# A change to a kernel

A Trainium2 kernel in raw Bass. Each change is traced through the code before it is run; then its result is given, and at the end why.

## The inputs

From the reference program:

~~~python
kernel_name = 'mk_flamingo_gated_d2_seqx_r8_11a623'
~~~

The reference program's inputs, by name, type and shape:

~~~text
x: float32 [16, 128, 128]
ctx_1024: float32 [16, 128, 128]
g_xattn: float32 [2]
g_ffn: float32 [2]
L0_xattn_Wq: float32 [128, 128]
L0_xattn_bq: float32 [128]
L0_xattn_Wk: float32 [128, 128]
L0_xattn_bk: float32 [128]
L0_xattn_Wv: float32 [128, 128]
L0_xattn_bv: float32 [128]
L0_xattn_Wo: float32 [128, 128]
L0_xattn_bo: float32 [128]
L0_ffn_router_w: float32 [128, 8]
L0_ffn_router_b: float32 [8]
L0_ffn_w1: float32 [8, 128, 1024]
L0_ffn_w2: float32 [8, 512, 128]
L1_xattn_w_q: float32 [128, 128]
L1_xattn_w_k: float32 [128, 128]
L1_xattn_w_v: float32 [128, 128]
L1_xattn_w_o: float32 [128, 128]
L1_ffn_W1: float32 [8, 128, 512]
L1_ffn_b1: float32 [8, 512]
L1_ffn_W2: float32 [8, 512, 128]
L1_ffn_b2: float32 [8, 128]
~~~

## The kernel

This version passes the check below. Parts that the changes do not touch are left out, as marked.

~~~python
import numpy as np
import concourse.bass as bass
from concourse import mybir
from contextlib import ExitStack
class Chain:
    def __init__(self, eng, sem):
        self.eng, self.sem, self.k = eng, sem, 0
    def link(self, ins):
        ins.then_inc(self.sem, 1)
        self.k += 1
        self.eng.wait_ge(self.sem, self.k)
def wait(eng, sem, count):
    if count > 0:
        eng.wait_ge(sem, count)
FFN = (512, 512)
def build(nc, A, out):
# ... lines 17 to 19 left out
    NB, T, D = A["x"].shape
    H, HD = 16, 8
    NE = A["rw"].shape[1]
# ... lines 23 to 25 left out
    G, GB = 4, NB // 4
    GT = GB * T
    NTOK = NB * T
    KD = NTOK // T - 1
    K = NE + KD
    KP = K + 1
    TT = NTOK // T
# ... lines 33 to 36 left out
    RW = 2 * R
# ... lines 38 to 41 left out
    ROUND = 1.5 * 2.0 ** 23
    MIDDLE = (T - 1) / 2
# ... lines 44 to 46 left out
    ROWS = 5
    ONES = 1.0019378662109375
# ... lines 49 to 55 stand in the diff
    def sem(name):
        return ctx.enter_context(nc.semaphore(name))
    def bc(ap, at, n):
        shape = list(ap.shape)
        return ap.unsqueeze(at).broadcast_to(shape[:at] + [n] + shape[at:])
    def scratch(name, shape, dt=f32):
        return nc.dram_tensor(name, shape, dt, kind="Internal").ap()
    with ctx:
# ... lines 64 to 68 left out
        b2pair_d = scratch("b2pair_d", (NE, D))
        bank = [ctx.enter_context(nc.psum_tensor(f"bank{i}", [128, 512], f32)) for i in range(4)]
        pairA = ctx.enter_context(nc.psum_tensor("pairA", [128, 2, 512], f32))
        pairB = ctx.enter_context(nc.psum_tensor("pairB", [128, 2, 512], f32))
# ... lines 73 to 75 left out
        mTp = bank[0].bitcast(bf16)[0:PARTS * HU, 0:T]
        ident = sb("ident", [128, 128])
# ... lines 78 to 84 stand in the diff
        iota_p = sb("iota_p", [128, T])
        iota_pb = sb("iota_pb", [128, T], bf16)
        place_b = sb("place_b", [128, NB], bf16)
        part = sb("part", [128, 1])
        spare = sb("spare", [128, KP])
# ... lines 90 to 96 stand in the diff
        wq0, wk0, wv0, wo0 = (sb(n, [128, 128]) for n in ("wq0", "wk0", "wv0", "wo0"))
        wq1, wk1, wv1, wo1 = (sb(n, [128, 128]) for n in ("wq1", "wk1", "wv1", "wo1"))
        bqk = sb("bqk", [1, 2, 128])
        bo_row = sb("bo_row", [1, 128])
        bv_col = sb("bv_col", [128, 1])
        rw = sb("rw", [128, NE])
        rb = sb("rb", [128, NE])
        len_row = sb("len_row", [1, 128])
# ... lines 105 to 107 left out
        xn = sb("xn", [128, NB, D])
        ctx_s = sb("ctx_s", [128, NB, D])
        big = sb("big", [128, NB, 128])
        ctxT = sb("ctxT", [128, NTOK])
        vals = sb("vals", [128, NB, D])
        vpad = sb("vpad", [128, 2, H // 2, 2, 3 * VW])
        qs = sb("qs", [128, 2, H, 2 * T], bf16)
        ks = sb("ks", [96, 2, H, 2 * T], bf16)
# ... lines 116 to 126 left out
        rl = sb("rl", [128, H])
        an = sb("an", [128, D])
        anT = sb("anT", [128, T])
        identb = sb("identb", [128, 128], bf16)
# ... lines 131 to 137 stand in the diff
        sm = sb("sm", [NB, 5, HD])
        band = sb("band", [NB, 2 * T])
        wvo = sb("wvo", [128, 128])
        bvo = sb("bvo", [128, 128])
# ... lines 142 to 148 stand in the diff
        oh = sb("oh", [128, NB, NE])
        ohb = sb("ohb", [128, NB + 1, NE], bf16)
        r16 = sb("r16", [128, 8, NB])
# ... lines 152 to 158 left out
        ohk = sb("ohk", [128, NB, 3, KP], bf16)
# ... lines 160 to 163 left out
        inv = sb("inv", [128, 4, KP])
        inv_i = sb("inv_i", [128, 2, KP], i32)
# ... lines 166 to 183 left out
        S = {}
        def s(name):
            if name not in S:
                S[name] = sem("s_" + name)
            return S[name]
        PE, DV, AC, SP, PO = [], [], [], [], []
        ch = {}
        def chain(eng, name):
            if name not in ch:
                ch[name] = Chain(eng, s("chain_" + name))
            return ch[name]
        BY_DVE, BY_POOL = (0, 1), (2, 3)
        MEAN, RSTD, NMR = (lnv[:, k, :] for k in (6, 3, 7))
        def stats(eng, b):
            return eng.bn_stats(st[:, b, :].rearrange("p a d -> p (a d)"), x[:, b, :].rearrange("p a d -> p (a d)"))
        def rstd(eng, c, nth, lo=0, hi=NB):
            me, mo, ve, vo = (st[:, lo:hi, k] for k in (1, 4, 2, 5))
            diff, total, var, y, t, u, mean, nmr = (lnv[:, k, lo:hi] for k in range(8))
            eng.tensor_tensor(diff, me, mo, ALU.subtract)
            eng.tensor_tensor(total, me, mo, ALU.add)
            c.link(eng.tensor_tensor(var, ve, vo, ALU.add))
            eng.tensor_scalar(mean, total, 0.5, None, ALU.mult)
            c.link(eng.tensor_tensor(t, diff, diff, ALU.mult))
            c.link(eng.scalar_tensor_tensor(u, t, D / 4.0, var, ALU.mult, ALU.add))
            c.link(eng.tensor_scalar(var, u, VSCALE / D, VSCALE * EPS, ALU.mult, ALU.add))
            c.link(eng.tensor_scalar(lni[:, lo:hi], var.bitcast(i32), 1, None, ALU.logical_shift_right))
            c.link(eng.tensor_scalar(y.bitcast(i32), lni[:, lo:hi], -1.0, float(GUESS - 2 ** 31), ALU.mult, ALU.add))
            c.link(eng.tensor_tensor(t, y, y, ALU.mult))
            c.link(eng.tensor_tensor(u, t, var, ALU.mult))
            c.link(eng.scalar_tensor_tensor(y, u, -K2, y, ALU.add, ALU.mult))
            c.link(eng.tensor_tensor(t, y, y, ALU.mult))
            c.link(eng.tensor_tensor(u, t, var, ALU.mult))
            c.link(eng.scalar_tensor_tensor(t, u, -10.0 / (3.0 * K1 ** 2), u, ALU.add, ALU.mult))
            c.link(eng.scalar_tensor_tensor(y, t, 5.0 / K1 ** 4, y, ALU.add, ALU.mult))
            eng.scalar_tensor_tensor(nmr, mean, -1.0, y, ALU.mult, ALU.mult).then_inc(s("rstd"), 1)
            eng.wait_ge(s("rstd"), nth)
        def spread(eng, c, lo, hi):
            me, mo, ve, vo = (st[:, lo:hi, k] for k in (1, 4, 2, 5))
            less, diff, total, var, u, mean = (lnv[:, k, lo:hi] for k in (0, 1, 2, 4, 5, 6))
            eng.tensor_tensor(diff, me, mo, ALU.subtract)
            eng.tensor_tensor(total, me, mo, ALU.add)
            c.link(eng.scalar_tensor_tensor(var, ve, D * EPS, vo, ALU.add, ALU.add))
            eng.tensor_scalar(mean, total, 0.5, None, ALU.mult)
            eng.tensor_scalar(less, total, -0.5, None, ALU.mult)
            c.link(eng.scalar_tensor_tensor(u, diff, 0.25, diff, ALU.mult, ALU.mult))
            eng.scalar_tensor_tensor(var, var, 1.0 / D, u, ALU.mult, ALU.add).then_inc(s("spread"), 1)
        def root(eng, nth, lo, hi):
            eng.wait_ge(s("spread"), nth)
# ... lines 232 to 239 stand in the diff
            return eng.activation(xn[:, b, :], x[:, b, :], ACT.Identity, bias=NMR[:, b:b + 1], scale=RSTD[:, b:b + 1])
        xn_made = {name: 0 for name in "DAP"}
        def normalise(nth, who, own=True):
            before_ = dict(xn_made)
            for queue, name, one in ((DV, "D", norm_dve), (AC, "A", norm_act), (PO, "P", norm_dve)):
                mine = [j for j in range(GB) if who[j] == name]
                if not mine:
                    continue
                xn_made[name] += G
                def run(eng, mine=mine, name=name, one=one):
                    eng.wait_ge(s("rstd"), nth)
                    for g in range(G):
                        for j in mine:
                            i = one(eng, g * GB + j)
                        i.then_inc(s(f"xn{name}"), 1)
                if own or name != "D":
                    queue.append(run)
            def ready(eng, g):
                for name in sorted(set(who)):
                    eng.wait_ge(s(f"xn{name}"), before_[name] + g + 1)
            return ready
        def warm(eng, bank_, n):
            for _ in range(n):
                eng.matmul(bank_, onesb[:, :], fill_b[:, :], start=True, stop=True)
        def load_x(eng, g):
            eng.dma_start(x[:, g * GB:(g + 1) * GB, :], A["x"][g * GB:(g + 1) * GB].rearrange("b t d -> t b d")).then_inc(s(f"x_in{g}"), 16)
        def loads_sp(eng):
            for g in range(G // 2):
                load_x(eng, g)
            for n, t in (("wv0", wv0), ("wo0", wo0), ("wq0", wq0), ("wk0", wk0)):
                eng.dma_start(t[:, :], A[n]).then_inc(s("w0"), 16)
            eng.dma_start(bqk[:, 0, :], A["bq"]).then_inc(s("w0"), 16)
            eng.dma_start(bqk[:, 1, :], A["bk"]).then_inc(s("w0"), 16)
            eng.dma_start(bo_row[:, :], A["bo"]).then_inc(s("w0"), 16)
            eng.dma_start(bv_col[:, :], A["bv"]).then_inc(s("w0"), 16)
            for n, t in (("wk1", wk1), ("wv1", wv1), ("wq1", wq1), ("wo1", wo1)):
                eng.dma_start(t[:, :], A[n]).then_inc(s("w1"), 16)
            eng.dma_start(rw[:, :], A["rw"]).then_inc(s("w1"), 16)
            eng.dma_start(rb[:, :], A["rb"].broadcast_to((128, NE))).then_inc(s("w1"), 16)
            eng.dma_start(b2a[:, :], A["b2"]).then_inc(s("w1"), 16)
            eng.dma_start(b2b[0:NE - 1, :], A["b2"][1:NE, :]).then_inc(s("w1"), 16)
            eng.dma_start(b2b[NE - 1:NE, :], A["b2"][0:1, :]).then_inc(s("w1"), 16)
# ... lines 282 to 288 left out
        def loads_act(eng):
            for g in range(G // 2, G):
                load_x(eng, g)
            eng.dma_start(gates[:, :], A["gates"].broadcast_to((128, 4))).then_inc(s("gates"), 16)
            for g in range(G):
                eng.dma_start(ctx_s[:, g * GB:(g + 1) * GB, :], A["ctx"][g * GB:(g + 1) * GB].rearrange("b t d -> t b d")).then_inc(s(f"ctx{g}"), 16)
            eng.wait_ge(s("gates"), 16)
            eng.activation(tg[:, :], gates[:, :], ACT.Tanh).then_inc(s("tg"), 1)
        AC.append(loads_act)
        def consts(eng):
# ... lines 299 to 315 stand in the diff
            eng.iota(first_of[:, :], pattern=[[-T, NE]], base=T * (NE - 1), channel_multiplier=0, allow_small_or_imprecise_dtypes=True)
            eng.iota(iota_p[:, :], pattern=[[1, T]], base=0, channel_multiplier=0, allow_small_or_imprecise_dtypes=True)
            eng.iota(iota_pb[:, :], pattern=[[1, T]], base=0, channel_multiplier=0, allow_small_or_imprecise_dtypes=True)
            eng.iota(part[:, :], pattern=[[0, 1]], base=0, channel_multiplier=1, allow_small_or_imprecise_dtypes=True)
            eng.iota(spare[:, :], pattern=[[T, KP]], base=NTOK, channel_multiplier=1, allow_small_or_imprecise_dtypes=True)
# ... lines 321 to 342 stand in the diff
            eng.tensor_tensor(b2a[:, :], b2a[:, :], b2b[:, :], ALU.add).then_inc(s("b2pair"), 1)
            eng.wait_ge(s("b2pair"), 2)
# ... lines 345 to 400 stand in the diff
            for g in range(G):
                i = eng.matmul(bank[g], wk1[:, :], ctxT[:, g * GT:(g + 1) * GT], start=True, stop=True)
                i.then_inc(s("kproj"), 1)
            warm(eng, bank[5], WARM[1])
        PE.append(a_pe)
        def a_act(eng):
# ... lines 407 to 433 stand in the diff
            eng.tensor_scalar(sm[:, 2, 0:1], sm[:, 1, 0:1], -1.0 / (H * T), None, ALU.mult).then_inc(s("corr"), 1)
            eng.wait_ge(s("corre"), 1)
            c.link(eng.reduce_sum(sm[:, 4, 0:1], sm[:, 3, :], AX))
            c.link(eng.reciprocal(sm[:, 4, 1:2], sm[:, 4, 0:1]))
            eng.wait_ge(s("consts"), 1)
            eng.tensor_scalar(band[:, T - HD:T], sm[:, 3, :], sm[:, 4, 1:2], None, ALU.mult)
            eng.tensor_scalar(band[:, 2 * T - HD:2 * T - 1], sm[:, 3, 0:HD - 1], sm[:, 4, 1:2], None, ALU.mult).then_inc(s("corr"), 1)
        DV.append(a_dve)
        def a_pool(eng):
# ... lines 443 to 448 stand in the diff
            eng.dma_start(band_d, band[:, :]).then_inc(s("band_d"), 16)
            eng.wait_ge(s("band_d"), 16)
            src = bass.AP(band_d.tensor, 0, [[1, T], [2 * T, NB], [1, T]])
            for g in range(G):
                eng.dma_start(big[:, g * GB:(g + 1) * GB, :], src[:, g * GB:(g + 1) * GB, :]).then_inc(s(f"ctx{g}"), 16)
        SP.append(a_sp)
        first_weights(A["wts0"], range(3, NE))
        def k_act(eng):
            for g in range(G):
                eng.wait_ge(s("kr1"), g + 1)
                eng.activation(parts[:, g, 1, :], res[:, g % 2, :], ACT.Copy).then_inc(s("k2"), 1)
        AC.append(k_act)
        def k_dve(eng):
            def rest(g):
                eng.wait_ge(s("k2"), g + 1)
                eng.tensor_tensor(parts[:, g, 2, :], res[:, g % 2, :], parts[:, g, 1, :], ALU.subtract).then_inc(s("kp"), 1)
            for g in range(G):
# ... lines 466 to 469 left out
                eng.tensor_tensor(res[:, g % 2, :], bank[g], parts[:, g, 0, :], ALU.subtract).then_inc(s("kr1"), 1)
# ... lines 471 to 501 left out
        def ctxmix_act(eng):
            for g in range(G):
                eng.wait_ge(s("gtp"), g + 1)
                if g >= 2:
# ... lines 506 to 511 stand in the diff
                eng.wait_ge(s("mix"), g + 1)
                v = x[:, g * GB:(g + 1) * GB, :].rearrange("p b d -> p (b d)")
                eng.tensor_tensor(v, bank[6 + g % 2], v, ALU.add).then_inc(s("x1"), 1)
# ... lines 515 to 521 stand in the diff
                for deco, steps in ((block.tensor, PE), (block.vector, DV), (block.scalar, AC), (block.sync, SP), (block.gpsimd, PO)):
                    def body(eng, steps=steps):
# ... lines 524 to 526 left out
        def nearest(eng, c, dst, src):
            c.link(eng.tensor_scalar(dst, src, ROUND, -ROUND, ALU.add, ALU.add))
# ... lines 529 to 552 stand in the diff
        def x1_out(eng):
            for g in range(G):
# ... lines 555 to 557 left out
        def rank_pe(nth):
            def pe(eng):
                eng.wait_ge(s("oh"), nth)
# ... lines 561 to 569 left out
                i.then_inc(s("rank"), 1)
            PE.append(pe)
        def xn_out(tag, xn_ready):
            def sp(eng):
                for g in range(G):
                    xn_ready(eng, g)
                    row_out(eng, tag, g, 0, xn)
# ... lines 577 to 583 stand in the diff
                floor_div(eng, c, cnt[:, 0, :], cnt[:, 1, :], bank[3][:, NB * NE:(NB + 1) * NE], T, T - 1)
                c.link(eng.tensor_scalar(pre[:, 0, 4:4 + NE], cnt[:, 0, :], -1.0, 0.0, ALU.add, ALU.max))
                for n, d in enumerate((1, 2, 4)):
                    c.link(eng.tensor_tensor(pre[:, n + 1, 4:4 + NE], pre[:, n, 4:4 + NE], pre[:, n, 4 - d:4 + NE - d], ALU.add))
# ... lines 588 to 613 stand in the diff
                eng.tensor_copy(te_i[:, 1, :], te_r[:, 2, :]).then_inc(s("te"), 1)
                c.link(eng.tensor_scalar(inv[:, 1, :], inv[:, 0, :], -1.0, 1.0, ALU.mult, ALU.add))
                c.link(eng.tensor_tensor(inv[:, 2, :], inv[:, 1, :], spare[:, :], ALU.mult))
                eng.tensor_tensor(inv_i[:, 1, :], inv[:, 3, :], inv[:, 2, :], ALU.add).then_inc(s("scatter"), 1)
            DV.append(dve)
            def act(eng):
                eng.wait_ge(s("tile"), 1)
                eng.activation(ohk[:, :, 1, :], ohk[:, :, 0, :], ACT.Copy, scale=part[:, 0:1]).then_inc(s("hotk"), 1)
            AC.append(act)
            def pe2(eng):
# ... lines 624 to 630 left out
                i.then_inc(s("inv"), 1)
# ... lines 632 to 634 left out
        def route_d():
            PE.append(lambda eng: warm(eng, bank[7], WARM[12]))
            rank_pe(2)
            KT = TT
            end, grown, whole, over_by = (ends[:, k, :] for k in range(4))
            base, crossed, first, back = of_tile[:, 0:2], of_tile[:, 2:4], of_tile[:, 4:5], of_tile[:, 5:6]
            expert, wrap, away, low, gate = (job[:, k, :] for k in range(5))
            at_tile, at_back, segTp, of_job = bank[3][0:1, 0:NJ], bank[3][0:1, 64:64 + NJ], bank[3][0:TT, 128:128 + T], bank[3][:, 256:256 + NJ]
            def dve(eng):
                c = chain(eng, "dve")
                eng.wait_ge(s("rank"), 2)
                rank = bank[3][:, 0:NB * NE].rearrange("p (b e) -> p b e", e=NE)
                c.link(eng.scalar_tensor_tensor(lw[:, 2, :, :], rank, -MIDDLE, oh[:, :, :], ALU.add, ALU.mult))
# ... lines 648 to 654 stand in the diff
                eng.wait_ge(s("tile"), 4)
                for half in (slice(0, NB // 2), slice(NB // 2, NB)):
                    eng.tensor_tensor(ohp[:, half, :], bc(iota_pb[:, :], 1, NB // 2), bc(place_b[:, half], 2, T), ALU.is_equal).then_inc(s("hot"), 1)
                eng.wait_ge(s("inv"), 2)
                c.link(eng.tensor_copy(inv[:, 0, 0:KT], bank[4][:, 0:KT]))
                eng.scalar_tensor_tensor(inv_i[:, 0, 0:KT], bank[4][:, KT:2 * KT], float(T), inv[:, 0, 0:KT], ALU.mult, ALU.add).then_inc(s("gather"), 1)
# ... lines 661 to 673 left out
                eng.tensor_tensor(begun[:, 2, :], begun[:, 0, :], begun[:, 1, :], ALU.subtract).then_inc(s("job_made"), 1)
# ... lines 675 to 684 left out
                eng.tensor_scalar(segT[:, :], segTp, back, None, ALU.subtract).then_inc(s("job_made"), 1)
# ... lines 686 to 691 left out
            def act(eng):
                eng.wait_ge(s("tile"), 3)
                eng.activation(ohk[:, :, 1, 0:KT], ohk[:, :, 0, 0:KT], ACT.Copy, scale=part[:, 0:1]).then_inc(s("hotk"), 1)
            AC.append(act)
            def pe2(eng):
# ... lines 697 to 703 left out
                i.then_inc(s("inv"), 1)
# ... lines 705 to 710 left out
                eng.transpose(segTp, seg[:, :], ident[:, :]).then_inc(s("job_sums"), 1)
# ... lines 712 to 722 left out
        def tiles(step):
            def run(eng):
# ... lines 725 to 732 stand in the diff
                eng.wait_ge(s("xbT"), g + 1)
                for b in range(g * GB, (g + 1) * GB):
                    i = eng.matmul(bank[6][:, b * NE:(b + 1) * NE], big[:, b, :], rw[:, :], start=True, stop=True)
                return i
            for g in range(G):
                ready_b(eng, g)
                if g >= 2:
                    eng.wait_ge(s("xbT"), g - 1)
# ... lines 741 to 744 left out
                    logits(g - 1)
# ... lines 746 to 756 stand in the diff
        def b_dve(eng):
            c = chain(eng, "dve")
            eng.wait_ge(s("logit"), 1)
            c.link(eng.tensor_tensor(logit[:, :, :], bank[6][:, 0:NB * NE].rearrange("p (b e) -> p b e", e=NE), bc(rb[:, :], 1, NB), ALU.add))
            c.link(eng.reduce_max(r16[:, 1, :], logit[:, :, :], AX))
            eng.tensor_tensor(lw[:, 0, :, :], logit[:, :, :], bc(r16[:, 1, :], 2, NE), ALU.subtract).then_inc(s("shifted"), 1)
            eng.wait_ge(s("consts"), 1)
# ... lines 764 to 772 stand in the diff
            eng.tensor_scalar(maxp[:, :], r16[:, 5, :], tg[:, 2:3], None, ALU.mult).then_inc(s("maxp"), 1)
        DV.append(b_dve)
        route_b(ready_b)
        SP.append(k_sp)
        def experts_b(wts, meanwhile):
# ... lines 778 to 785 left out
            def fetch(eng, slot, e):
                eng.dma_start(wring[:, slot, 0:W0], wts[e].rearrange("a p w -> (a p) w")).then_inc(w_in[slot], 16)
            def weights(eng, t):
# ... lines 789 to 792 left out
                slot, use = ring(t)
# ... lines 794 to 798 left out
            def turn_over(eng, t):
                wait(eng, n["xT"], t.k)
                wait(eng, *row_in(t))
                eng.transpose(bank[0][:, 0:T], xt[:, t.x, 0:D], ident[:, :]).then_inc(n["xTp"], 1)
            def up(eng, t):
                slot, use = ring(t)
                wait(eng, n["xT"], t.k + 1)
                wait(eng, n["act"], t.k - 1)
                wait(eng, w_in[slot], (use + 1) * 16)
                P = (pairA, pairB)[t.bank]
# ... lines 809 to 813 left out
            def down(eng, t):
                slot, use = ring(t)
# ... lines 816 to 878 left out
            def gather(eng, t):
# ... lines 880 to 917 left out
        def experts_d(wts, gate):
# ... lines 919 to 931 left out
            def job_block(engine, row, k):
                _, values = nc.values_load_multi_w_load_instructions(
# ... lines 934 to 951 left out
            def up(eng, i, tau):
# ... lines 953 to 956 left out
                P = (pairA, pairB)[i % 2]
# ... lines 958 to 985 left out
            def relu_act(eng):
                for i in range(NI):
# ... lines 988 to 990 left out
                    for c_ in range(C1 // 2):
                        j = eng.activation(act[:, i % 2, c_, :], (pairA, pairB)[i % 2][:, 0, c_ * T:(c_ + 1) * T], ACT.Relu,
                                           bias=wring[:, i % RW, F1 + c_:F1 + c_ + 1])
# ... lines 994 to 1034 left out
            def gather(eng, t):
# ... lines 1036 to 1040 left out
            def scatter(eng, t):
                wait(eng, n["y"], last_job(t) + 1)
                wait(eng, s("xb2"), t + 1)
                eng.indirect_dma_start(out=out.rearrange("b t d -> (b t) d"), out_offset=bass.IndirectOffsetOnAxis(ap=inv_i[:, 0, t:t + 1], axis=0),
                                       in_=xs[:, t, D:2 * D], in_offset=None).then_inc(s("y_out_d"), 16)
            def pool(eng):
                eng.wait_ge(s("gather"), 2)
# ... lines 1048 to 1067 left out
        def load_ones(eng, slot):
            eng.dma_start(kslot[slot][SK:SM, :, :], kslot[0][SK:SM, :, :]).then_inc(s("ones"), 16)
# ... lines 1070 to 1077 left out
            load_rows(eng, kslot, kparts_d, pair, 1)
        def load_queries(eng, pair):
# ... lines 1080 to 1086 stand in the diff
        experts_b(A["wts0"], early_keys)
        QS = HD ** -0.5
# ... lines 1089 to 1094 left out
        def ready_c(eng, k):
            eng.wait_ge(s("xnA"), xn_before["A"] + (1, 2, 4, 8, 12)[k])
            if k < 3:
                eng.wait_ge(s("xnD"), xn_before["D"] + (1, 2, 4)[k])
# ... lines 1099 to 1122 left out
        def q_copy(eng, k):
            b, n = CHUNKS[k]
            eng.wait_ge(s("xcTp"), k + 1)
            eng.activation(big[:, b:b + n, :].rearrange("p b t -> p (b t)"), t_bank(k)[:, 0:n * T], ACT.Copy).then_inc(s("xcT"), 1)
        def q_first(eng, k):
            g, mine, w = cols(k)
            eng.wait_ge(s("qproj"), k + 1)
            eng.activation(parts[:, g, 0, mine], p_bank(k)[:, 0:w], ACT.Copy, scale=QS).then_inc(s("q1"), 1)
# ... lines 1131 to 1140 left out
            eng.tensor_copy(parts[:, g, 1, mine], res[:, k % 2, 0:w]).then_inc(s("q2"), 1)
        def q_third(eng, k):
# ... lines 1143 to 1150 stand in the diff
            warm(eng, bank[7], WARM[10])
            q_transposes(eng, 2)
            warm(eng, bank[7], WARM[11])
# ... lines 1154 to 1156 left out
        def normal(eng, *batches):
            for b in batches:
                norm_act(eng, b).then_inc(s("xnA"), 1)
        def q_act(eng):
            eng.activation(gt[:, 0, 0:1], zeros[:, 0:1], ACT.Exp)
            eng.wait_ge(s("rstd"), RSTD_C0)
# ... lines 1163 to 1166 left out
            eng.wait_ge(s("rstd"), RSTD_C1)
            normal(eng, 6, 7)
            q_copy(eng, 2)
            q_first(eng, 2)
# ... lines 1171 to 1181 stand in the diff
            def take(g):
                eng.wait_ge(s(f"x_in{g}"), 32)
                for j in range(GB):
                    i = stats(eng, slice(g * GB + j, g * GB + j + 1))
                return i
# ... lines 1187 to 1193 stand in the diff
            q_rest(eng, 0)
# ... lines 1195 to 1201 stand in the diff
            c.link(take(3))
            spread(eng, c, 2 * GB, NB)
# ... lines 1204 to 1211 left out
        class At:
# ... lines 1213 to 1220 left out
            def half(self, k):
# ... lines 1222 to 1480 left out
            eng.tensor_tensor(ohb[:, 0:NB, :], bc(iota_e[:, :], 1, NB), bc(d_, 2, NE), ALU.is_equal).then_inc(s("oh"), 1)
# ... lines 1482 to 1521 left out
~~~

## The check

Each version is built for the chip and then run in the instruction-level simulator with its race detector on. The run must end, and the outputs must be finite and agree with the reference within bounds. A version can fail by a data race, a semaphore race, a deadlock, NaN or inf, wrong values, a read of memory that it has not written, or a refusal by the build. The simulator fills memory that was never written with NaN and refuses most reads of bytes that still belong to an earlier tile.

## Change 1, to the kernel above

~~~diff
--- before.py
+++ after.py
@@ -49,7 +49,8 @@
     HU = H // 2
     NU = 2 * NB
     VW = 16
-    WARM = (20, 22, 30, 10, 44, 12, 3, 3, 2, 4, 6, 2, 18)
+    WARM = (24, 18, 18, 10, 18, 12, 3, 3, 2, 4, 6, 2, 18)
+    V_WARM = (20,)
     ctx = ExitStack()
     def sb(name, shape, dt=f32):
         return ctx.enter_context(nc.sbuf_tensor(name, shape, dt))
@@ -78,7 +79,6 @@
         before = sb("before", [128, 128], bf16)
         onesb = sb("onesb", [128, 128], bf16)
         onesf = sb("onesf", [128, 128])
-        onehot_b = sb("onehot_b", [128, NB, NB])
         iota_e = sb("iota_e", [128, NE])
         iota_tile = sb("iota_tile", [1, KD])
         first_of = sb("first_of", [128, NE])
@@ -90,7 +90,7 @@
         edge = sb("edge", [128, 2])
         two_of = sb("two_of", [128, 2])
         slot_of = sb("slot_of", [128, TT])
-        tile_at = sb("tile_at", [128, TT])
+        tile_at = sb("tile_at", [128, KP])
         gates = sb("gates", [128, 4])
         tg = sb("tg", [128, 4])
         half_gate = sb("half_gate", [128, 1])
@@ -131,7 +131,6 @@
         st = sb("st", [128, NB, 6])
         lnv = sb("lnv", [128, 8, NB])
         lni = sb("lni", [128, NB], i32)
-        sums = sb("sums", [NB, 128])
         sumsT = sb("sumsT", [128, 2, NB])
         ks_sb = sb("ks_sb", [NB, 128])
         prod = sb("prod", [NB, 128])
@@ -142,7 +141,6 @@
         gt = sb("gt", [128, 2, 512])
         parts = sb("parts", [128, G, PARTS, GT], bf16)
         res = sb("res", [128, 2, GT])
-        ohr = sb("ohr", [128, NB, NB])
         fill_b = sb("fill_b", [128, 512], bf16)
         logit = sb("logit", [128, NB, NE])
         lw = sb("lw", [128, 3, NB, NE])
@@ -232,8 +230,10 @@
             eng.tensor_tensor(lnv[:, 3, lo:hi], lnv[:, 4, lo:hi], neg_half[:, lo:hi], ALU.pow).then_inc(s("root"), 1)
             eng.wait_ge(s("root"), nth)
             eng.tensor_tensor(lnv[:, 7, lo:hi], lnv[:, 0, lo:hi], lnv[:, 3, lo:hi], ALU.mult).then_inc(s("rstd"), 1)
-        RSTD_A, RSTD_B, RSTD_C0, RSTD_C1, RSTD_C, RSTD_D = 1, 2, 3, 4, 5, (6, 7, 8, 9)
-        ROOT_D = (4, 5, 6, 7)
+        ROOT_A, RSTD_A = (1, 2), (1, 2)
+        ROOT_B, RSTD_B = (3, 4, 5), (3, 4, 5)
+        ROOT_C, (RSTD_C0, RSTD_C1, RSTD_C) = (6, 7, 8), (6, 7, 8)
+        ROOT_D, RSTD_D = (9, 10, 11, 12), (9, 10, 11, 12)
         def norm_dve(eng, b):
             return eng.tensor_scalar(xn[:, b, :], x[:, b, :], MEAN[:, b:b + 1], RSTD[:, b:b + 1], ALU.subtract, ALU.mult)
         def norm_act(eng, b):
@@ -299,17 +299,13 @@
             eng.memset(onesb[:, :], 1.0)
             eng.memset(fill_b[:, :], 0.0).then_inc(s("first_consts"), 1)
             eng.memset(ident[:, :], 0.0).then_inc(s("c0"), 1)
-            eng.wait_ge(s("c0"), 1)
-            eng.affine_select(out=ident[:, :], in_=ident[:, :], compare_op=ALU.not_equal, fill=1.0,
-                              base=0, pattern=[[-1, 128]], channel_multiplier=1).then_inc(s("first_consts"), 1)
-            eng.memset(onehot_b[:, :, :], 0.0).then_inc(s("c0"), 1)
             eng.memset(onesf[:, :], 1.0)
             eng.memset(zeros[:, :], 0.0)
             eng.memset(neg_half[:, :], -0.5)
             eng.memset(len_row[:, :], float(T))
-            eng.wait_ge(s("c0"), 2)
-            eng.affine_select(out=onehot_b[:, :, :], in_=onehot_b[:, :, :], compare_op=ALU.not_equal, fill=1.0,
-                              base=0, pattern=[[1, NB], [-1, NB]], channel_multiplier=0).then_inc(s("first_consts"), 1)
+            eng.wait_ge(s("c0"), 1)
+            eng.affine_select(out=ident[:, :], in_=ident[:, :], compare_op=ALU.not_equal, fill=1.0,
+                              base=0, pattern=[[-1, 128]], channel_multiplier=1).then_inc(s("first_consts"), 1)
             eng.memset(before[:, :], 1.0)
             eng.iota(iota_e[:, :], pattern=[[1, NE]], base=0, channel_multiplier=0, allow_small_or_imprecise_dtypes=True)
             eng.iota(iota_tile[:, :], pattern=[[1, KD]], base=0, channel_multiplier=0, allow_small_or_imprecise_dtypes=True)
@@ -321,22 +317,21 @@
             eng.iota(edge[:, :], pattern=[[T, 2]], base=0, channel_multiplier=T, allow_small_or_imprecise_dtypes=True)
             eng.iota(two_of[:, :], pattern=[[2, 2]], base=0, channel_multiplier=2, allow_small_or_imprecise_dtypes=True)
             eng.iota(slot_of[:, :], pattern=[[T, TT]], base=0, channel_multiplier=1, allow_small_or_imprecise_dtypes=True)
-            eng.iota(tile_at[:, :], pattern=[[T, TT]], base=0, channel_multiplier=0, allow_small_or_imprecise_dtypes=True)
+            eng.iota(tile_at[:, :], pattern=[[T, KP]], base=0, channel_multiplier=0, allow_small_or_imprecise_dtypes=True)
             eng.memset(ohb[:, :, :], 0.0)
             eng.memset(pre[:, :, :], 0.0)
             eng.memset(band[:, :], 0.0).then_inc(s("c0"), 1)
-            eng.wait_ge(s("c0"), 3)
+            eng.wait_ge(s("c0"), 2)
             eng.affine_select(out=two_of[:, 1:2], in_=two_of[:, 1:2], compare_op=ALU.not_equal, fill=1000.0,
                               base=1 - TT, pattern=[[0, 1]], channel_multiplier=1)
             eng.affine_select(out=before[:, :], in_=before[:, :], compare_op=ALU.is_gt, fill=0.0,
                               base=0, pattern=[[1, 128]], channel_multiplier=-1)
             eng.tensor_copy(identb[:, :], ident[:, :])
             eng.memset(vpad[:, :, :, :, :], 0.0).then_inc(s("c0"), 1)
-            eng.wait_ge(s("c0"), 4)
+            eng.wait_ge(s("c0"), 3)
             eng.memset(vpad[:, :, :, :, HD:HD + 1], 1.0).then_inc(s("consts"), 1)
-            eng.wait_ge(s("consts"), 1)
-            eng.memset(ks[64:96, :, :, :].rearrange("p a h t -> p (a h t)").bitcast(f32), ONES).then_inc(s("consts"), 1)
-            eng.wait_ge(s("consts"), 2)
+            for half in range(2):
+                root(eng, ROOT_A[half], half * NB // 2, (half + 1) * NB // 2)
             eng.wait_ge(s("w1"), 16 * 9)
             eng.wait_ge(s("tg"), 1)
             eng.tensor_scalar(half_gate[:, :], tg[:, 3:4], 0.5, None, ALU.mult).then_inc(s("b2pair"), 1)
@@ -345,56 +340,59 @@
             eng.tensor_scalar(b2a[:, :], b2a[:, :], half_gate[0:NE, :], None, ALU.mult).then_inc(s("b2pair"), 1)
             eng.wait_ge(s("b2pair"), 3)
             eng.dma_start(b2pair_d, b2a[:, :]).then_inc(s("b2pair_d"), 16)
-            eng.wait_ge(s("b2pair_d"), 16)
         PO.append(consts)
         def a_stats(eng):
             c = chain(eng, "dve")
-            for b in range(NB):
-                if b % GB == 0:
-                    eng.wait_ge(s(f"x_in{b // GB}"), 16)
-                i = stats(eng, slice(b, b + 1))
-            c.link(i)
-            rstd(eng, c, RSTD_A)
+            eng.memset(ks[64:96, :, :, :].rearrange("p a h t -> p (a h t)").bitcast(f32), ONES).then_inc(s("key_ones"), 1)
+            for half in range(2):
+                for b in range(half * NB // 2, (half + 1) * NB // 2):
+                    if b % GB == 0:
+                        eng.wait_ge(s(f"x_in{b // GB}"), 16)
+                    i = stats(eng, slice(b, b + 1))
+                c.link(i)
+                spread(eng, c, half * NB // 2, (half + 1) * NB // 2)
         DV.append(a_stats)
-        def a_weights(eng):
-            eng.wait_ge(s("first_consts"), 3)
-            eng.tensor_tensor(ohr[:, :, :], onehot_b[:, :, :], bc(RSTD, 2, NB), ALU.mult).then_inc(s("ohr"), 1)
-        DV.append(a_weights)
         def a_csum(eng):
             for g in range(G):
                 eng.wait_ge(s("ctxT"), g + 1)
                 i = eng.reduce_sum(sumsT[:, 1, g * GB:(g + 1) * GB], ctxT[:, g * GT:(g + 1) * GT].rearrange("p (b t) -> p b t", t=T), AX)
             i.then_inc(s("csum"), 1)
         DV.append(a_csum)
-        XSUM, WVO, SUMST, QKSUM = 1, 2, 3, 4
+        WVO, XSUM, KSUM, QSUM = 1, 2, 3, 4
         def a_pe(eng):
             eng.wait_ge(s("first_consts"), 1)
             warm(eng, bank[7], WARM[0])
             eng.wait_ge(s("first_consts"), 2)
-            for g in range(G):
+            eng.wait_ge(s("w0"), 16 * 8)
+            eng.matmul(bank[3][:, 0:128], wv0[:, :], wo0[:, :], start=True, stop=True)
+            eng.matmul(bank[3][:, 128:256], bv_col[:, 0:1].broadcast_to((128, 128)), wo0[:, :], start=True, stop=False)
+            eng.matmul(bank[3][:, 128:256], onesf[0:1, :], bo_row[:, :], start=False, stop=True).then_inc(s("a_products"), 1)
+            def turned(g):
                 eng.wait_ge(s(f"ctx{g}"), 16)
                 if g >= 2:
                     eng.wait_ge(s("ctxT"), g - 1)
                 for j in range(GB):
                     i = eng.transpose(bank[g % 2][:, j * T:(j + 1) * T], ctx_s[:, g * GB + j, :], ident[:, :])
                 i.then_inc(s("ctxTp"), 1)
-            eng.wait_ge(s("ohr"), 1)
-            for b in range(NB):
-                eng.matmul(bank[4][0:NB, 0:D], ohr[:, b, :], x[:, b, :], start=(b == 0), stop=False)
-            i = eng.matmul(bank[4][0:NB, 0:D], NMR, onesf[:, :], start=False, stop=True)
-            i.then_inc(s("a_products"), 1)
-            eng.wait_ge(s("w0"), 16 * 8)
-            eng.matmul(bank[3][:, 0:128], wv0[:, :], wo0[:, :], start=True, stop=True)
-            eng.matmul(bank[3][:, 128:256], bv_col[:, 0:1].broadcast_to((128, 128)), wo0[:, :], start=True, stop=False)
-            eng.matmul(bank[3][:, 128:256], onesf[0:1, :], bo_row[:, :], start=False, stop=True).then_inc(s("a_products"), 1)
-            eng.wait_ge(s("sums"), 1)
-            eng.transpose(bank[5][:, 0:NB], sums[:, :], ident[0:NB, 0:NB]).then_inc(s("a_products"), 1)
-            eng.wait_ge(s("sumsT"), 1)
+            def summed(half):
+                lo, hi = half * NB // 2, (half + 1) * NB // 2
+                eng.wait_ge(s("rstd"), RSTD_A[half])
+                eng.matmul(bank[4][:, lo:hi], onesf[:, :], NMR[:, lo:hi], start=True, stop=False, skip_group_check=True)
+                for b in range(lo, hi):
+                    i = eng.matmul(bank[4][:, b:b + 1], x[:, b, :], RSTD[:, b:b + 1], start=False, stop=True, skip_group_check=True)
+                return i
+            turned(0)
+            turned(1)
+            summed(0)
+            turned(2)
+            turned(3)
+            summed(1).then_inc(s("a_products"), 1)
             eng.wait_ge(s("csum"), 1)
-            for j, w in enumerate((wq0, wk0)):
+            for j, w in ((1, wk0), (0, wq0)):
+                if j == 0:
+                    eng.wait_ge(s("sumsT"), 1)
                 eng.matmul(bank[6 + j][0:NB, 0:128], sumsT[:, j, :], w[:, :], start=True, stop=False)
-                i = eng.matmul(bank[6 + j][0:NB, 0:128], len_row[0:1, 0:NB], bqk[0:1, j, :], start=False, stop=True)
-            i.then_inc(s("a_products"), 1)
+                eng.matmul(bank[6 + j][0:NB, 0:128], len_row[0:1, 0:NB], bqk[0:1, j, :], start=False, stop=True).then_inc(s("a_products"), 1)
             eng.wait_ge(s("ctxT"), G)
             eng.wait_ge(s("w1"), 16 * 9)
             eng.wait_ge(s("wvo"), 1)
@@ -407,27 +405,26 @@
             for g in range(G):
                 eng.wait_ge(s("ctxTp"), g + 1)
                 eng.activation(ctxT[:, g * GT:(g + 1) * GT], bank[g % 2], ACT.Copy).then_inc(s("ctxT"), 1)
+                if g == 1:
+                    eng.wait_ge(s("a_products"), WVO)
+                    eng.wait_ge(s("tg"), 1)
+                    eng.activation(wvo[:, :], bank[3][:, 0:128], ACT.Copy, scale=tg[:, 0:1])
+                    eng.activation(bvo[:, :], bank[3][:, 128:256], ACT.Copy, scale=tg[:, 0:1]).then_inc(s("wvo"), 1)
             eng.wait_ge(s("a_products"), XSUM)
-            eng.activation(sums[:, :], bank[4][0:NB, 0:D], ACT.Copy).then_inc(s("sums"), 1)
-            eng.wait_ge(s("a_products"), WVO)
-            eng.wait_ge(s("tg"), 1)
+            eng.activation(sumsT[:, 0, :], bank[4][:, 0:NB], ACT.Copy).then_inc(s("sumsT"), 1)
             eng.wait_ge(s("w1"), 16 * 9)
-            eng.activation(wvo[:, :], bank[3][:, 0:128], ACT.Copy, scale=tg[:, 0:1])
-            eng.activation(bvo[:, :], bank[3][:, 128:256], ACT.Copy, scale=tg[:, 0:1]).then_inc(s("wvo"), 1)
-            eng.wait_ge(s("a_products"), SUMST)
-            eng.activation(sumsT[:, 0, :], bank[5][:, 0:NB], ACT.Copy).then_inc(s("sumsT"), 1)
             eng.activation(wo1[:, :], wo1[:, :], ACT.Copy, scale=tg[:, 1:2])
-            for g in range(G):
-                if g == 2:
-                    eng.wait_ge(s("corr"), 1)
-                    eng.activation(sm[:, 3, :], sm[:, 0, :], ACT.Exp, bias=sm[:, 2, 0:1], scale=1.0 / (H * T)).then_inc(s("corre"), 1)
+            eng.wait_ge(s("corr"), 1)
+            eng.activation(sm[:, 3, :], sm[:, 0, :], ACT.Exp, bias=sm[:, 2, 0:1], scale=1.0 / (H * T)).then_inc(s("corre"), 1)
+            for g in range(G):
                 eng.wait_ge(s("kproj"), g + 1)
                 eng.activation(parts[:, g, 0, :], bank[g], ACT.Copy).then_inc(s("k1"), 1)
         AC.append(a_act)
         def a_dve(eng):
             c = chain(eng, "dve")
-            eng.wait_ge(s("a_products"), QKSUM)
+            eng.wait_ge(s("a_products"), KSUM)
             c.link(eng.tensor_copy(ks_sb[:, :], bank[7][0:NB, 0:128]))
+            eng.wait_ge(s("a_products"), QSUM)
             c.link(eng.tensor_tensor(prod[:, :], bank[6][0:NB, 0:128], ks_sb[:, :], ALU.mult))
             c.link(eng.reduce_sum(sm[:, 0, :], prod[:, :].rearrange("p (h c) -> p c h", c=HD), AX))
             c.link(eng.reduce_max(sm[:, 1, 0:1], sm[:, 0, :], AX))
@@ -443,6 +440,7 @@
             eng.wait_ge(s("wvo"), 1)
             eng.wait_ge(s("a_products"), XSUM)
             eng.tensor_tensor(x[:, :, :], x[:, :, :], bc(bvo[:, :], 1, NB), ALU.add).then_inc(s("xb"), 1)
+            eng.wait_ge(s("b2pair_d"), 16)
         PO.append(a_pool)
         def a_sp(eng):
             eng.wait_ge(s("corr"), 2)
@@ -506,6 +504,7 @@
                     eng.wait_ge(s("mix"), g - 1)
                 eng.activation(gt[:, g % 2, :], bank[4 + g % 2], ACT.Copy).then_inc(s("gt"), 1)
         AC.append(ctxmix_act)
+        SPREADS = ((0, 2 * GB), (2 * GB, 3 * GB), (3 * GB, NB))
         def ctxmix_dve(eng):
             eng.wait_ge(s("xb"), 1)
             for g in range(G):
@@ -515,7 +514,10 @@
                 eng.wait_ge(s("x1"), g + 1)
                 for j in range(GB):
                     i = stats(eng, slice(g * GB + j, g * GB + j + 1))
-            chain(eng, "dve").link(i)
+                if g >= 1:
+                    c = chain(eng, "dve")
+                    c.link(i)
+                    spread(eng, c, *SPREADS[g - 1])
         DV.append(ctxmix_dve)
         def emit():
             with nc.Block(no_gpsimd_drain=True) as block:
@@ -529,24 +531,17 @@
         def floor_div(eng, c, dst, tmp, src, n, more=0):
             c.link(eng.tensor_scalar(tmp, src, 1.0 / n, (more + 0.5) / n - 0.5, ALU.mult, ALU.add))
             nearest(eng, c, dst, tmp)
-        def values():
-            def v_pe(eng):
-                for g in range(G):
-                    eng.wait_ge(s("xbT"), G)
-                    if g >= 2:
-                        eng.wait_ge(s("v"), g - 1)
-                    for j in range(GB):
-                        i = eng.matmul(bank[g % 2][:, j * 128:(j + 1) * 128], ctxT[:, g * GT + j * T:g * GT + (j + 1) * T], wv1[:, :],
-                                       start=True, stop=True)
-                    i.then_inc(s("vproj"), 1)
-                eng.wait_ge(s("v"), G)
-            PE.append(v_pe)
-            def v_act(eng):
-                for g in range(G):
-                    eng.wait_ge(s("vproj"), g + 1)
-                    eng.activation(vals[:, g * GB:(g + 1) * GB, :],
-                                   bank[g % 2].rearrange("p (b d) -> p b d", b=GB), ACT.Copy).then_inc(s("v"), 1)
-            AC.append(v_act)
+        def v_pe(eng):
+            for g in range(G):
+                for j in range(GB):
+                    i = eng.matmul(bank[3 + g][:, j * 128:(j + 1) * 128], ctxT[:, g * GT + j * T:g * GT + (j + 1) * T], wv1[:, :],
+                                   start=True, stop=True)
+                i.then_inc(s("vproj"), 1)
+        def v_act(eng):
+            for g in range(G):
+                eng.wait_ge(s("vproj"), g + 1)
+                eng.activation(vals[:, g * GB:(g + 1) * GB, :],
+                               bank[3 + g].rearrange("p (b d) -> p b d", b=GB), ACT.Copy).then_inc(s("v"), 1)
         def row_out(eng, tag, g, half, src):
             v = rows_d[tag].rearrange("(b t) (w d) -> w t b d", t=T, w=2)[half]
             eng.dma_start(v[:, g * GB:(g + 1) * GB, :], src[:, g * GB:(g + 1) * GB, :]).then_inc(s("rows_" + tag), 16)
@@ -577,7 +572,7 @@
             SP.append(sp)
         def route_b(xn_ready):
             rank_pe(1)
-            values()
+            PE.append(lambda eng: warm(eng, bank[5], V_WARM[0]))
             def dve(eng):
                 c = chain(eng, "dve")
                 eng.wait_ge(s("rank"), 1)
@@ -588,26 +583,26 @@
                 rank = bank[3][:, 0:NB * NE].rearrange("p (b e) -> p b e", e=NE)
                 c.link(eng.scalar_tensor_tensor(cnt[:, 2, :], pre[:, 3, 3:3 + NE], float(T), first_of[:, :], ALU.mult, ALU.add))
                 c.link(eng.scalar_tensor_tensor(lw[:, 0, :, :], rank, float(T), bc(cnt[:, 2, :], 1, NB), ALU.is_ge, ALU.mult))
-                c.link(eng.tensor_tensor(lw[:, 1, :, :], rank, lw[:, 0, :, :], ALU.add))
+                c.link(eng.scalar_tensor_tensor(lw[:, 1, :, :], rank, NE * T - MIDDLE, lw[:, 0, :, :], ALU.add, ALU.add))
                 c.link(eng.tensor_tensor(lw[:, 2, :, :], lw[:, 1, :, :], oh[:, :, :], ALU.mult))
                 c.link(eng.reduce_sum(r16[:, 6, :], lw[:, 2, :, :], AX))
-                c.link(eng.scalar_tensor_tensor(r16[:, 0, :], r16[:, 3, :], float(T), r16[:, 6, :], ALU.mult, ALU.add))
-                slot, q, tile = (r16[:, k, :] for k in (0, 6, 7))
-                floor_div(eng, c, tile, q, slot, T)
-                eng.tensor_tensor(ohk[:, :, 0, :], bc(iota_p[:, 0:KP], 1, NB), bc(tile, 2, KP), ALU.is_equal).then_inc(s("tile"), 1)
-                eng.scalar_tensor_tensor(place_b[:, :], tile, -float(T), slot, ALU.mult, ALU.add).then_inc(s("tile"), 1)
+                slot, start = (r16[:, k, :] for k in (0, 7))
+                c.link(eng.scalar_tensor_tensor(slot, r16[:, 2, :], float(T), r16[:, 6, :], ALU.mult, ALU.add))
+                c.link(eng.tensor_scalar(start, slot, T * ROUND, -T * ROUND, ALU.add, ALU.add))
+                eng.tensor_tensor(ohk[:, :, 0, :], bc(tile_at[:, :], 1, NB), bc(start, 2, KP), ALU.is_equal).then_inc(s("tile"), 1)
+                eng.scalar_tensor_tensor(place_b[:, :], slot, MIDDLE, start, ALU.add, ALU.subtract).then_inc(s("tile"), 1)
                 eng.wait_ge(s("tile"), 1)
                 eng.tensor_tensor(ohk[:, :, 2, :], ohk[:, :, 0, :], bc(iota_pb[:, 0:NB], 2, KP), ALU.mult).then_inc(s("hotb"), 1)
                 eng.wait_ge(s("tile"), 2)
                 for half in (slice(0, NB // 2), slice(NB // 2, NB)):
                     eng.tensor_tensor(ohp[:, half, :], bc(iota_pb[:, :], 1, NB // 2), bc(place_b[:, half], 2, T), ALU.is_equal).then_inc(s("hot"), 1)
+                eng.wait_ge(s("inv"), 1)
+                c.link(eng.tensor_copy(inv[:, 0:2, :], bank[4][:, 0:2 * KP].rearrange("p (a k) -> p a k", a=2)))
+                eng.scalar_tensor_tensor(inv_i[:, 0, :], bank[4][:, 2 * KP:3 * KP], float(T), inv[:, 1, :], ALU.mult, ALU.add).then_inc(s("gather"), 1)
+                eng.scalar_tensor_tensor(inv[:, 3, :], bank[4][:, 2 * KP:3 * KP], float(T), inv[:, 1, :], ALU.mult, ALU.add)
                 c.link(eng.tensor_tensor(te_f[:, :, :], bc(pre[0:1, 3, 4:4 + NE], 1, KD), bc(iota_tile[:, :], 2, NE), ALU.is_le))
                 c.link(eng.reduce_sum(te_r[:, 0, :], te_f[:, :, :], AX))
                 c.link(eng.tensor_scalar(te_r[:, 1, :], te_r[:, 0, :], float(NE - 1), None, ALU.min))
-                eng.wait_ge(s("inv"), 1)
-                c.link(eng.tensor_copy(inv[:, 0:3, :], bank[4][:, 0:3 * KP].rearrange("p (a k) -> p a k", a=3)))
-                c.link(eng.scalar_tensor_tensor(inv[:, 3, :], inv[:, 2, :], float(T), inv[:, 1, :], ALU.mult, ALU.add))
-                eng.tensor_copy(inv_i[:, 0, :], inv[:, 3, :]).then_inc(s("gather"), 1)
                 c.link(eng.tensor_scalar(te_r[:, 0, :], te_r[:, 1, :], float(NE - 1), -float(NE), ALU.is_ge, ALU.mult))
                 c.link(eng.scalar_tensor_tensor(te_r[:, 2, :], te_r[:, 1, :], 1.0, te_r[:, 0, :], ALU.add, ALU.add))
                 eng.tensor_copy(te_i[:, 0, :], te_r[:, 1, :])
@@ -648,7 +643,7 @@
                 slot, start = (r16[:, k, :] for k in (0, 7))
                 c.link(eng.reduce_sum(slot, lw[:, 2, :, :], AX))
                 c.link(eng.tensor_scalar(start, slot, T * ROUND, -T * ROUND, ALU.add, ALU.add))
-                eng.tensor_tensor(ohk[:, :, 0, 0:KT], bc(tile_at[:, :], 1, NB), bc(start, 2, KT), ALU.is_equal).then_inc(s("tile"), 1)
+                eng.tensor_tensor(ohk[:, :, 0, 0:KT], bc(tile_at[:, 0:KT], 1, NB), bc(start, 2, KT), ALU.is_equal).then_inc(s("tile"), 1)
                 eng.scalar_tensor_tensor(place_b[:, :], slot, MIDDLE, start, ALU.add, ALU.subtract).then_inc(s("tile"), 1)
                 eng.wait_ge(s("tile"), 3)
                 eng.tensor_tensor(ohk[:, :, 2, 0:KT], ohk[:, :, 0, 0:KT], bc(iota_pb[:, 0:NB], 2, KT), ALU.mult).then_inc(s("hotb"), 1)
@@ -725,8 +720,31 @@
                 for k in range(K):
                     step(eng, Tile(k))
             return run
-        DV.append(lambda eng: rstd(eng, chain(eng, "dve"), RSTD_B))
-        ready_b = normalise(RSTD_B, "DDDA")
+        NORM_B = ("AAPP", "AAPP", "AADD", "ADDD")
+        xn_b = dict(xn_made)
+        for name in xn_made:
+            xn_made[name] += "".join(NORM_B).count(name)
+        def normal_b(eng, name, one, g):
+            eng.wait_ge(s("rstd"), RSTD_B[max(g - 1, 0)])
+            for j in range(GB):
+                if NORM_B[g][j] == name:
+                    one(eng, g * GB + j).then_inc(s(f"xn{name}"), 1)
+        def ready_b(eng, g):
+            for name in "ADP":
+                done = "".join(NORM_B[:g + 1]).count(name)
+                if done:
+                    eng.wait_ge(s(f"xn{name}"), xn_b[name] + done)
+        def norms_pool(eng):
+            root(eng, ROOT_B[0], *SPREADS[0])
+            for g in range(2):
+                normal_b(eng, "P", norm_dve, g)
+            root(eng, ROOT_B[1], *SPREADS[1])
+            root(eng, ROOT_B[2], *SPREADS[2])
+        PO.append(norms_pool)
+        def norms_dve(eng):
+            for g in range(2, G):
+                normal_b(eng, "D", norm_dve, g)
+        DV.append(norms_dve)
         def b_pe(eng):
             warm(eng, bank[2], WARM[2])
             def logits(g):
@@ -746,11 +764,19 @@
             logits(G - 1).then_inc(s("logit"), 1)
         PE.append(b_pe)
         def b_act(eng):
-            for g in range(G):
+            def copied(g):
                 eng.wait_ge(s("xbTp"), g + 1)
                 eng.wait_ge(s("gtp"), G)
                 eng.activation(big[:, g * GB:(g + 1) * GB, :], bank[g % 2].rearrange("p (b t) -> p b t", b=GB), ACT.Copy)\
                    .then_inc(s("xbT"), 1)
+            normal_b(eng, "A", norm_act, 0)
+            normal_b(eng, "A", norm_act, 1)
+            copied(0)
+            normal_b(eng, "A", norm_act, 2)
+            copied(1)
+            copied(2)
+            normal_b(eng, "A", norm_act, 3)
+            copied(3)
             eng.wait_ge(s("shifted"), 1)
             eng.activation(lw[:, 1, :, :], lw[:, 0, :, :], ACT.Exp).then_inc(s("lexp"), 1)
         AC.append(b_act)
@@ -764,9 +790,8 @@
             c.link(eng.tensor_tensor(oh[:, :, :], logit[:, :, :], bc(r16[:, 1, :], 2, NE), ALU.is_equal))
             c.link(eng.scalar_tensor_tensor(lw[:, 2, :, :], oh[:, :, :], -float(NE), bc(iota_e[:, :], 1, NB), ALU.mult, ALU.add))
             c.link(eng.tensor_reduce(r16[:, 2, :], lw[:, 2, :, :], AX, ALU.min))
-            c.link(eng.tensor_scalar(r16[:, 3, :], r16[:, 2, :], float(NE), None, ALU.add))
-            eng.tensor_tensor(ohb[:, 0:NB, :], bc(iota_e[:, :], 1, NB), bc(r16[:, 3, :], 2, NE), ALU.is_equal).then_inc(s("oh"), 1)
-            c.link(eng.tensor_tensor(oh[:, :, :], bc(iota_e[:, :], 1, NB), bc(r16[:, 3, :], 2, NE), ALU.is_equal))
+            eng.scalar_tensor_tensor(ohb[:, 0:NB, :], bc(iota_e[:, :], 1, NB), -float(NE), bc(r16[:, 2, :], 2, NE), ALU.add, ALU.is_equal).then_inc(s("oh"), 1)
+            c.link(eng.scalar_tensor_tensor(oh[:, :, :], bc(iota_e[:, :], 1, NB), -float(NE), bc(r16[:, 2, :], 2, NE), ALU.add, ALU.is_equal))
             eng.wait_ge(s("lexp"), 1)
             c.link(eng.reduce_sum(r16[:, 4, :], lw[:, 1, :, :], AX))
             c.link(eng.reciprocal(r16[:, 5, :], r16[:, 4, :]))
@@ -1080,7 +1105,7 @@
             load_rows(eng, qslot, qparts_d, pair, 0)
         def early_keys(eng):
             eng.wait_ge(s("kparts_d"), 16 * 4 * G)
-            eng.wait_ge(s("consts"), 2)
+            eng.wait_ge(s("key_ones"), 1)
             load_ones(eng, 2)
             for pair in range(3):
                 load_keys(eng, pair)
@@ -1143,8 +1168,11 @@
             g, mine, w = cols(k)
             eng.wait_ge(s("q2"), k + 1)
             eng.tensor_tensor(parts[:, g, 2, mine], res[:, k % 2, 0:w], parts[:, g, 1, mine], ALU.subtract).then_inc(s("qp"), 1)
+        PE.append(v_pe)
+        AC.append(v_act)
         def q_pe(eng):
             warm(eng, bank[7], WARM[4])
+            eng.wait_ge(s("v"), G)
             for k in range(FIRST_CHUNKS):
                 q_transposes(eng, k)
                 q_product(eng, k)
@@ -1171,11 +1199,11 @@
             eng.wait_ge(s("rstd"), RSTD_C)
         AC.append(q_act)
         def q_pool(eng):
-            root(eng, 1, 0, GB)
-            root(eng, 2, GB, 2 * GB)
+            root(eng, ROOT_C[0], 0, GB)
+            root(eng, ROOT_C[1], GB, 2 * GB)
             for k in range(EARLY_CHUNKS):
                 q_second_pool(eng, k)
-            root(eng, 3, 2 * GB, NB)
+            root(eng, ROOT_C[2], 2 * GB, NB)
         PO.append(q_pool)
         def q_dve(eng):
             c = chain(eng, "dve")
@@ -1187,7 +1215,7 @@
             c.link(take(0))
             spread(eng, c, 0, GB)
             c.link(take(1))
-            eng.wait_ge(s("root"), 1)
+            eng.wait_ge(s("root"), ROOT_C[0])
             norm_dve(eng, 0).then_inc(s("xnD"), 1)
             norm_dve(eng, 2).then_inc(s("xnD"), 1)
             spread(eng, c, GB, 2 * GB)
@@ -1195,7 +1223,7 @@
             take(2)
             q_third(eng, 0)
             q_rest(eng, 1)
-            eng.wait_ge(s("root"), 2)
+            eng.wait_ge(s("root"), ROOT_C[1])
             norm_dve(eng, 4).then_inc(s("xnD"), 1)
             norm_dve(eng, 5).then_inc(s("xnD"), 1)
             q_third(eng, 1)
~~~

### Trace

1. Inventory of the diff, in order.
   - Warm-up counts change. `onehot_b`, `sums` and `ohr` go, and `tile_at` grows to `KP` columns.
   - Root and rstd numbering becomes A (1,2), B (3,4,5), C (6,7,8), D (9..12).
   - `consts`: `c0` and `first_consts` are renumbered, the `ks` ones move to DVE under `key_ones`, two `root` calls are added, and the `b2pair_d` wait moves.
   - `a_stats` uses `spread` on halves. `a_pe` is reordered, with `summed` in `bank[4]`. `a_act` and `a_dve` follow.
   - `ctxmix_dve` spreads after g=1,2,3.
   - `values` becomes `v_pe`/`v_act` on banks 3..6, queued after `experts_b`.
   - `route_b` gets new slot arithmetic, and `bank[4]` is read in another order.
   - B normalisation is split over ACT, Pool and DVE per group. `b_act` interleaves. `b_dve` drops `r16[3]`.
   - Waits in `early_keys`, `q_pool` and `q_dve` are renumbered.

2. Semaphore totals. Each `root` increments `root` and `rstd` once, and each `spread` increments `spread` once. A gives 2, B gives 3 (total 5), C gives 3 (total 8) and D gives 4 (total 12). `q_dve` waits for 6 and 7, the first two C roots. All counts agree.

3. `consts`. `c0` is incremented by `ident`, `band` and `vpad`, with waits 1, 2, 3. Is `neg_half` complete before `root`? It precedes the `band` increment, and Pool waits for `c0` 2, so yes. `ident` gets its diagonal before `first_consts` 2, which is what PE waits for. `onesf` and `len_row` precede that increment too. `key_ones` is incremented once by the DVE memset and awaited before `load_ones`.

4. Could phase A deadlock? DVE's statistics need only `x_in`, and Pool `root` needs `spread` 1. PE runs `turned(0)`, `turned(1)`, then `summed(0)` on `rstd` 1. `turned(2)` needs `ctxT` 1, which ACT gives at g=0. At g=1 ACT waits for `a_products` 1, posted before `turned(0)`. No cycle.

5. Sums. `onesf.T @ NMR[:, 0:8]` starts `bank[4][:, 0:8]`, and column b then adds `x[:, b, :].T @ RSTD`. The second half's start clears bits of the whole bank but not data, as the Trainium skill's PSUM page states, and half 0 is finished by then. Half 1's start sets the bits for columns 8..15. Row 7 is `less * rstd`, or -mean·rstd. Values hold. `a_products` runs WVO 1, XSUM 2, KSUM 3, QSUM 4. KSUM goes to bank 7 and QSUM to bank 6, so the early DVE read of bank 7 meets PE on another bank.

6. `x` is overwritten by Pool after XSUM, which follows every `summed` read and all A statistics. That access is closed.

7. B counts. A: 2,4,6,7. P: 2,4,4,4. D: 0,0,2,5. `ready_b(3)` needs A 7. ACT reaches `normal_b` 3 after `copied(2)`, which needs `xbTp` 3, and PE posts that before `ready_b(3)`. No cycle. `rstd` thresholds are 3,3,4,5 for g=0..3, matching `SPREADS`.

8. The earlier start of B: which accesses did the old single `rstd` wait order? Formerly `ready_b(0)` followed `rstd(...)`, queued on DVE after the whole `ctxmix_dve` loop, so all four x1 additions were complete. Now `ready_b(0)` and `ready_b(1)` need only `rstd` 3, which comes from `spread` 3 at the end of DVE's g=1 trip.

9. Bank 6. DVE's g=2 trip reads it in `eng.tensor_tensor(v, bank[6 + g % 2], v, ALU.add).then_inc(s("x1"), 1)`, giving `x1` 3. PE writes it in `logits(0)`: `i = eng.matmul(bank[6][:, b * NE:(b + 1) * NE], big[:, b, :], rw[:, :], start=True, stop=True)`, after `xbT` 1.
   - `xbT` 1 comes from `copied(0)`, which waits `xbTp` 1 and `gtp` 4.
   - `xbTp` 1 comes after `ready_b(0)`: A 2 and P 2, both behind `rstd` 3.
   - `logits(0)` runs in PE's trip g=1, whose `ready_b(1)` asks A 4 and P 4, again behind `rstd` 3, and no D.
   No printed wait carries `x1` 3.

10. Could the mix on PE supply it? The mix alternates banks 6 and 7, so mix g=3 reuses bank 7 and needs the g=1 read, `x1` 2. The need for the g=2 read of bank 6 first arises at `logits(0)`. The context-mix PE lines are left out, so an extra wait there cannot be excluded. The printed chain leaves the g=2 DVE read and the PE write of bank 6 unordered, on all 128 partitions. The Trainium skill's PSUM page asks for guarding by bank × quadrant. `logits(1)` is closed, since `ready_b(2)` needs `rstd` 4, from a spread after `x1` 3.

11. Group 0 and 1 writes of `xn` overlap DVE work on other groups of `x`, so those columns are disjoint. Banks 0 and 1 for the transposes follow the earlier k readers, because ACT waits `kr1` 4 before `gt`, and PE needs `gt`.

12. `route_b` arithmetic. `r16[2]` = e-NE, and NE·T-MIDDLE restores the offset, so slot = position - 63.5. Rounding by T·1.5·2^23 gives the tile start without ties, and adding MIDDLE gives the place 0..127. `tile_at` spans KP starts. Correct.

13. `bank[4]` in `route_b`. `gather` is incremented on the `inv_i` instruction, and the following `scalar_tensor_tensor(inv[:, 3, :], bank[4][:, 2 * KP:3 * KP], ...)` still reads the bank. Are later PE writes to it ordered after that read? The expert copies that would decide this are left out, as is the mapping of banks 4..7. It stays a second, weaker suspicion.

14. `v_pe` writes banks 3..6 with no wait after the experts. `up`/`down` reuse and the output bank are left out, so this is undecided. `v` 4 is awaited before the q transposes. ACT runs `v_act` before `q_act`, so that pair has no cycle.

15. Weighing. Counts, values and operands hold. The one fault followed on printed lines is the lost ordering between x1's g=2 read of bank 6 and `logits(0)`. Its long intervening chain makes actual overlap unlikely, but a detector that follows semaphores should report it. Steps 13 and 14 point the same way. The forecast is a data race in PSUM, tempered by the unseen mix lines.

Verdict before the run: it fails with a data race (chance of passing: 36 in 100).

### Result

The version failed with a data race.

~~~text
PsumBankConflict: PSUM bank conflict (core 0): PE WRITE(pairB) and the earlier DVE READ(pairB) both use PSUM bank 6, partitions 0-31, and nothing orders them: the earlier instruction is DVE instruction #70 and engine PE is only synchronized with DVE instructions through #69.
Prior Instruction I-3307 : DVE TensorTensor wait:S[s_mix]>=3 out=[dt.float32@x_set+1024:[[2048, 128], [1, 512]]] in=[dt.float32@pairB_set:[[1024, 128], [1, 512]], dt.float32@x_set+1024:[[2048, 128], [1, 512]]] op=AluOpType.add  update:S[s_x1]++1
Current Instruction I-230 :  PE Matmult wait:S[s_xbT]>=1 out=[dt.float32@pairB_set:[[1024, 128], [1, 8]]] in=[dt.float32@rw_set:[[8, 128], [1, 8]], dt.float32@big_set:[[2048, 128], [1, 128]]] start_tensor_calc=True stop_tensor_calc=True tile_size=(128, 128) tile_position=(0, 0) 
~~~

## Trying a fix

Steps 8 to 10 found it: PE, at `S[s_xbT]>=1`, runs `logits(0)`; DVE #70 is the g=2 read, `s_mix` 3. A wait for `x1` 3 there orders bank 6. Step 13's `bank[4]` read after `gather` is likely the same slip, so it moves before the increment.

~~~diff
--- before.py
+++ after.py
@@ -599,6 +599,6 @@
                 eng.wait_ge(s("inv"), 1)
                 c.link(eng.tensor_copy(inv[:, 0:2, :], bank[4][:, 0:2 * KP].rearrange("p (a k) -> p a k", a=2)))
+                eng.scalar_tensor_tensor(inv[:, 3, :], bank[4][:, 2 * KP:3 * KP], float(T), inv[:, 1, :], ALU.mult, ALU.add)
                 eng.scalar_tensor_tensor(inv_i[:, 0, :], bank[4][:, 2 * KP:3 * KP], float(T), inv[:, 1, :], ALU.mult, ALU.add).then_inc(s("gather"), 1)
-                eng.scalar_tensor_tensor(inv[:, 3, :], bank[4][:, 2 * KP:3 * KP], float(T), inv[:, 1, :], ALU.mult, ALU.add)
                 c.link(eng.tensor_tensor(te_f[:, :, :], bc(pre[0:1, 3, 4:4 + NE], 1, KD), bc(iota_tile[:, :], 2, NE), ALU.is_le))
                 c.link(eng.reduce_sum(te_r[:, 0, :], te_f[:, :, :], AX))
@@ -749,4 +749,5 @@
             warm(eng, bank[2], WARM[2])
             def logits(g):
+                eng.wait_ge(s("x1"), G - 1)
                 eng.wait_ge(s("xbT"), g + 1)
                 for b in range(g * GB, (g + 1) * GB):
~~~

`x1` 3 is posted by the reported bank 6 read itself, and its `mix` 3 is likely posted by PE before `b_pe` starts, so no cycle should arise. The swap changes no value or count and puts both last `bank[4]` reads behind `gather`. The main remaining risk is `v_pe`, which writes banks 3 to 6 after expert lines that are left out. Chance of passing: 80 in 100.

The patched version passed the check.

The pass confirms the missing order on bank 6; the patched version was not run on a chip. The `x1` wait cures it and gives up the overlap of `logits(0)` with the context mix's g=2 addition; one wait before `logits(0)` would do, as later trips find it met. The swap, a guess at left-out PE lines, was not tested alone and is not proven. The forecast's "behind `gather`" is wrong: both reads now precede its increment.

## Why change 1 failed

The rule comes from the message: two engines may not use one PSUM bank on the same partitions unless a chain of waits orders them. Before the change, `rstd(eng, chain(eng, "dve"), RSTD_B)` was queued after the whole `ctxmix_dve` loop and every B normalisation waited for it, so the transposes and `logits(0)` came after all four `x1` additions.

On a chip the order is missing too; by the Trainium skill's PSUM page, simultaneous access raises `PSUM_COLLISION` and mostly corrupts the read. Whether the two overlap in time is not run.

The trace in hindsight. The verdict was right, by the right cause. Steps 8 to 10 decided it. Step 10's doubt about left-out mix lines is settled, since PE was ordered only through DVE #69. Steps 13 and 14 rested on left-out lines. The patched version keeps `v_pe` on banks 3 to 6 and passes, so step 14 is no fault for the checker. It moves the late `bank[4]` read, so its pass alone does not decide step 13. Step 15 should have lent neither step weight.

To carry over. When one late statistic is split into per-group ones so that the next phase starts early, list every PSUM bank that phase reads or writes. Check that its new wait chain covers the old phase's last access, read or write, by another engine to each of those banks on the same partitions, not only the group's own data.
